# A change to a kernel

A Trainium2 kernel in raw Bass. Each change is traced through the code before it is run; then its result is given, and at the end why.

## The inputs

From the reference program:

~~~python
kernel_name = 'mk_xattn_ffn_d1_seqx_r4_e65c50'
~~~

The reference program's inputs, by name, type and shape:

~~~text
x: float32 [4, 512, 512]
fside_BxS2xS2_0: float32 [4, 512, 512]
ctx_1024: float32 [4, 512, 256]
L0_ffn_router_w: float32 [512, 8]
L0_ffn_gate_proj: float32 [8, 512, 256]
L0_ffn_up_proj: float32 [8, 512, 256]
L0_ffn_down_proj: float32 [8, 256, 512]
~~~

## The kernel

This version passes the check below. Parts that the changes do not touch are left out, as marked.

~~~python
from contextlib import ExitStack
from functools import partial
import concourse.bass as bass
from concourse import mybir
F32 = mybir.dt.float32
F16 = mybir.dt.float16
BF16 = mybir.dt.bfloat16
I32 = mybir.dt.int32
ALU = mybir.AluOpType
ACT = mybir.ActivationFunctionType
AX = mybir.AxisListType
P = 128
LN_EPS = 1e-5
EPS = 1e-6
QMAX = 127.0
ROUND = 12582912.0
X_SCALE = 256.0
A_SCALE = 16.0
# ... lines 19 to 43 stand in the diff
def ahead(stage):
    return 2 if stage in TWO_AHEAD else 1 if stage in ONE_AHEAD else 0
class Signals:
    def __init__(self, nc, ctx):
        self.nc, self.ctx, self.made = nc, ctx, {}
    def __call__(self, name):
        if name not in self.made:
# ... lines 51 to 88 stand in the diff
    I = w2.shape[2]
    E, _, F = gate_w.shape
    J = T // P
    C = D // P
    IC = I // P
    FC = F // P
    NT = B * J
    N = B * T
    TOPK = 2
    TILES = (N * TOPK + E * (P - 1)) // P
    EPB = E // B
    PPB = 3 * EPB
    assert TILES % 2 == 1 and O1 == T == D and 2 * I == O1 and C * F == FC * D
    tokens_dram = nc.dram_tensor("tokens", (N + P, D), F32).ap()
    with ExitStack() as ctx:
        def sb(name, shape, dt):
            return ctx.enter_context(nc.sbuf_tensor(name, shape, dt))
        def ps(name):
            return ctx.enter_context(nc.psum_tensor(name, [P, 2, 512], F32))
        sem = Signals(nc, ctx)
        gu_hi = sb("gu_hi", [P, E, C, 2 * F], F16)
        gu_lo = sb("gu_lo", [P, E, C, 2 * F], BF16)
        dn_hi = sb("dn_hi", [P, E, FC, D], F16)
        dn_lo = sb("dn_lo", [P, E, FC, D], BF16)
        identf = sb("identf", [P, P], F32)
# ... lines 114 to 119 stand in the diff
        scatter_at = sb("scatter_at", [P, TILES], I32)
        slot_weight = sb("slot_weight", [P, TILES], F32)
        expert_at = sb("expert_at", [P, TILES], I32)
        scatter_after = sb("scatter_after", [P, TILES], I32)
        bank_t, bank_r, bank_q, bank_h = ps("bank_t"), ps("bank_r"), ps("bank_q"), ps("bank_h")
        hold_p = sb("hold_p", [P, TILES], F32)
        hold_v = sb("hold_v", [P, 1], F32)
        def hold(pool, i):
# ... lines 128 to 137 stand in the diff
            return part1.enter_context(nc.sbuf_tensor(name, shape, dt))
        x_in = tmp("x_in", [P, J, D], F32)
# ... lines 140 to 151 stand in the diff
        x1 = tmp("x1", [P, J, D], F32)
        xn2 = tmp("xn2", [P, J, D], F32)
        xn2T = tmp("xn2T", [P, 2, 2, D], F32)
        stage = tmp("stage", [P, 3, C * F], F32)
        stats = tmp("stats", [P, 2, J, 6], F32)
        mv = tmp("mv", [P, 2, J, 2], F32)
        rstd = tmp("rstd", [P, 2, J], F32)
        shift = tmp("shift", [P, 2, J], F32)
        amax = [tmp(f"amax{k}", [P, 2, n], F32) for k, n in ((0, C), (1, IC))]
        ratio = [tmp(f"ratio{k}", [P, n], F32) for k, n in ((0, C), (1, IC))]
        smooth = [tmp(f"smooth{k}", [P, 2, n], F32) for k, n in ((0, C), (1, IC))]
        rmax = tmp("rmax", [P, 2, 2, J], F32)
        scale = tmp("scale", [P, 2, 2, J], F32)
        inv = tmp("inv", [P, 2, 2, J], F32)
        x_dram = x.rearrange("b (p j) d -> b p j d", j=J)
        out_dram = out[0:N].rearrange("(b p j) d -> b p j d", b=B, j=J)
        tokens_out = tokens_dram[0:N].rearrange("(b p j) d -> b p j d", b=B, j=J)
        w1_dram = w1.rearrange("b (j p) d -> b p j d", p=P)
        w2_dram = w2.rearrange("b (j p) i -> b p j i", p=P)
        expert_dram = (gate_w.rearrange("e (c p) f -> e p c f", p=P), up_w.rearrange("e (c p) f -> e p c f", p=P),
                       down_w.rearrange("e (c p) d -> e p c d", p=P))
        def staged(m):
            return stage[:, m % 3].rearrange("p (c f) -> p c f", c=C if m % 3 < 2 else FC)
        def parts(b, m):
# ... lines 176 to 203 stand in the diff
        def _(sp):
            sp.dma_start(rw[:], router_w.rearrange("(c p) e -> p c e", p=P)).then_inc(sem("router_in"), 16)
# ... lines 206 to 234 stand in the diff
                   **{f"load expert {m}": partial(load_expert, m) for m in range(PPB)}})
            sp.wait_ge(sem("zeroed"), 1)
            sp.dma_start(tokens_dram[N:N + P], zeros[:]).then_inc(sem("pad_stored"), 16)
            sp.wait_ge(sem("router_in"), 16)
        @block.gpsimd
        def _(pool):
            pool.memset(identf[:], 0.0).then_inc(sem("blank"), 1)
# ... lines 242 to 274 stand in the diff
                    ring_h.emptied(pool, "product 2", j, b)
# ... lines 276 to 282 stand in the diff
        def _(dve):
            def moments(b, which, src, ready, per_batch):
                for j in range(J):
                    if j < per_batch:
                        dve.wait_ge(ready, upto(b, per_batch, j) * (16 if per_batch == 1 else 1))
# ... lines 288 to 328 stand in the diff
                    rows = slice(n * J // cuts, (n + 1) * J // cuts)
# ... lines 330 to 360 stand in the diff
                    ring_q.emptied(dve, "tokens B", 1, b - 1)
                for j in range(J):
                    bank = ring_h.empty(dve, "product 2", j, b)
# ... lines 364 to 384 stand in the diff
                act.wait_ge(sem(f"shift{which}"), upto(b, 1))
                for j in range(J):
                    act.activation(dst[:, j], src[:, j], ACT.Identity, bias=shift[:, which, j:j + 1],
# ... lines 388 to 408 stand in the diff
                        act.wait_ge(sem(f"inv{which}{side}"), upto(b, cuts, j * cuts // J))
                    ins = act.activation(t[:, j], t[:, j], ACT.Identity, bias=ROUND, scale=inv[:, which, side, j:j + 1])
# ... lines 411 to 417 stand in the diff
            def high(m, b):
# ... lines 419 to 429 stand in the diff
                    act.activation(xn2T[:, pair, j], bank, ACT.Copy).then_inc(ring_q.taken, 1)
# ... lines 431 to 457 stand in the diff
                for c in range(chunks):
                    bank = ring.fill(pe, stage, c, b)
# ... lines 460 to 481 stand in the diff
                        ins = pe.matmul(bank, lhs[:, c, j * P:(j + 1) * P], rhs[:, c], start=(c == 0), stop=(c == lhs.shape[1] - 1))
                    ins.then_inc(ring_h.filled, 1)
            def tokens(stage, pair, b):
                pe.wait_ge(sem("xn2_ready"), upto(b, J, 2 * pair + 1))
                for j in range(2):
                    bank = ring_q.fill(pe, stage, j, b)
                    for c in range(C):
                        ins = pe.transpose(bank[:, c * P:(c + 1) * P], xn2[:, 2 * pair + j, c * P:(c + 1) * P], identf[:])
                    ins.then_inc(ring_q.filled, 1)
# ... lines 491 to 498 left out
            def columns(stage, src, chunks, ready, per_batch):
                return partial(transposed, ring_t, stage, src, chunks, ready, per_batch)
            def quantised(stage, src, chunks, ready):
                return partial(transposed, ring_q, stage, src, chunks, ready, 1)
            def loaded(stage, src, chunks, ready):
                def run(b):
                    pe.wait_ge(ready, 16 * upto(b, 1))
                    for c in range(chunks):
                        bank = ring_t.fill(pe, stage, c, b)
                        for j in range(J):
                            ins = pe.transpose(bank[:, j * P:(j + 1) * P], src[:, j, c * P:(c + 1) * P], identf[:])
                        ins.then_inc(ring_t.filled, 1)
                return run
# ... lines 512 to 528 stand in the diff
        part1.close()
        K = TOPK
        XG = 4
        def buf(name, shape, dt=F32):
            return ctx.enter_context(nc.sbuf_tensor(name, shape, dt))
# ... lines 534 to 563 left out
        earlier = buf("earlier", [P, TILES, E])
        first_tile = buf("first_tile", [P, TILES])
        xg = buf("xg", [P, XG, D])
        xT = [buf(f"xT{k}", [P, 2, C, P], F16) for k in range(2)]
        gated = [buf(f"gated{k}", [P, F]) for k in range(2)]
        aT = [buf(f"aT{k}", [P, 2, FC, P], F16) for k in range(2)]
        with ExitStack() as sorting:
            number = sorting.enter_context(nc.sbuf_tensor("number", [P, P, K * NT], F16))
            in_lane = sorting.enter_context(nc.sbuf_tensor("in_lane", [P, P, K * NT], F16))
            in_tile = sorting.enter_context(nc.sbuf_tensor("in_tile", [P, TILES, K * NT], F16))
            packed = sorting.enter_context(nc.sbuf_tensor("packed", [P, 3, TILES, K * NT], F16))
        y = buf("y", [P, TILES, D])
        bank_x, bank_gu, bank_a, bank_y = bank_t, bank_r, bank_q, bank_h
# ... lines 577 to 609 left out
            pool.wait_ge(sem("tokens_stored"), 16 * B)
            for i in range(XG):
                gather(i)
            pool.wait_ge(sem("x1_stored"), 16 * B)
# ... lines 614 to 621 left out
        def _(dve):
# ... lines 623 to 683 left out
            then(dve.scalar_tensor_tensor(out=unused[:], in0=table[:, 0:TILES], scalar=0.0, in1=pad_row[:], op0=ALU.is_equal, op1=ALU.mult))
            then(dve.scalar_tensor_tensor(out=row_of_slot[:], in0=table[:, 0:TILES], scalar=-1.0, in1=unused[:], op0=ALU.add, op1=ALU.add))
            dve.tensor_scalar(gather_at[:], row_of_slot[:], float(N), None, ALU.min).then_inc(sem("gather_ready"), 1)
            dve.tensor_copy(scatter_at[:], row_of_slot[:]).then_inc(sem("scatter_ready"), 1)
            then(dve.tensor_tensor(slot_weight[:], table[:, TILES:2 * TILES], table[:, 2 * TILES:], ALU.add))
            dve.tensor_scalar(slot_weight[:], slot_weight[:], 1.0 / (C_SCALE * A_SCALE), None, ALU.mult).then_inc(sem("weights_ready"), 1)
            def x_low(i):
# ... lines 691 to 698 stand in the diff
                    dve.wait_ge(sem("y_filled"), i - 1)
                dve.tensor_tensor(aT[i % 2][:, 1].rearrange("p c t -> p (c t)"), bank_a[:, i % 2, 0:F],
                                  aT[i % 2][:, 0].rearrange("p c t -> p (c t)"), ALU.subtract).then_inc(sem("a_low"), 1)
            def up_times_gate(i):
                dve.wait_ge(sem("gate_done"), i + 1)
                dve.scalar_tensor_tensor(out=gated[i % 2][:], in0=bank_gu[:, i % 2, F:2 * F], scalar=A_SCALE / X_SCALE,
                                         in1=gated[i % 2][:], op0=ALU.mult, op1=ALU.mult).then_inc(sem("gu_taken"), 1)
# ... lines 706 to 714 left out
        def _(act):
            act.wait_ge(sem("shifted"), 1)
            act.activation(prob[:], work[:], ACT.Exp).then_inc(sem("exp_done"), 1)
            act.wait_ge(sem("exp_done"), 1)
            act.activation(gated[0][:, 0:1], identf[:, 0:1], ACT.Silu).then_inc(sem("warmed"), 1)
            act.wait_ge(sem("warmed"), 1)
            act.wait_ge(sem("weights_ready"), 1)
            def x_high(i):
# ... lines 723 to 729 stand in the diff
                    act.wait_ge(sem("a_filled"), i - 1)
                act.activation(gated[i % 2][:], bank_gu[:, i % 2, 0:F], ACT.Silu, scale=1.0 / X_SCALE).then_inc(sem("gate_done"), 1)
            def a_high(i):
                act.wait_ge(sem("a_filled"), i + 1)
                if i >= 2:
                    act.wait_ge(sem("y_filled"), i - 1)
                act.activation(aT[i % 2][:, 0].rearrange("p c t -> p (c t)"), bank_a[:, i % 2, 0:F], ACT.Copy).then_inc(sem("a_high"), 1)
# ... lines 737 to 772 left out
                    pe.wait_ge(sem("x_low"), i - 1)
# ... lines 774 to 778 left out
                    pe.wait_ge(sem("x_low"), i + 1)
# ... lines 780 to 834 left out
    B, T, D = arrays["in_x"].shape
    E = arrays["in_L0_ffn_router_w"].shape[1]
# ... lines 837 to 841 left out
~~~

## The check

Each version is built for the chip and then run in the instruction-level simulator with its race detector on. The run must end, and the outputs must be finite and agree with the reference within bounds. A version can fail by a data race, a semaphore race, a deadlock, NaN or inf, wrong values, a read of memory that it has not written, or a refusal by the build. The simulator fills memory that was never written with NaN and refuses most reads of bytes that still belong to an earlier tile. The race detector takes semaphore waits and drains, with what follows from them, as order. Queue order serves between TensorE's matmuls and transposes, except in the row-tile case below; on another engine it does not order a compute instruction's write after an earlier compute instruction's read, whatever the distance. It also counts as data races, when nothing orders them, two engines on one PSUM bank and 32-partition quadrant, reads included; two matmuls from different row tiles of one tiling mode into one bank and quadrant; and two Pool instructions in which different Q7 cores both read or both write the same 16 partitions, the cores being counted from each operand's start partition. A wait on an engine's compute instruction covers its earlier compute instructions. Most reads of SBUF or PSUM bytes last written under another tensor's name are refused, padding included.

## Change 1, to the kernel above

~~~diff
--- before.py
+++ after.py
@@ -19,25 +19,25 @@
 C_SCALE = 1024.0
 SP_ORDER = ["load x", "load expert 0", "load expert 1", "load w1", "store x1", "load expert 2", "load expert 3",
             "load expert 4", "store tokens", "load expert 5", "load x again", "load w2"]
-POOL_ORDER = ["deviation 2", "deviation 1", "low 0", "low 1", "root 2", "low 2", "root 1", "smooth w2", "low 3",
-              "smooth w1", "low 4", "residual", "low 5"]
-DVE_ORDER = ["moments 2", "moments 1", "shift 2", "product 1", "w2 columns", "gate times up", "shift 1", "a columns",
-             "ratio 2", "w1 columns", "smoothing 2", "x columns", "ratio 1", "smooth a", "smoothing 1", "a scales",
-             "smooth x", "w2 scales", "x scales", "w1 scales", "product 2"]
-ACT_ORDER = ["high 0", "high 1", "normalise 2", "silu", "tokens B", "normalise 1", "high 2", "tokens A",
+POOL_ORDER = ["deviation 2", "deviation 1", "low 0", "gate times up", "low 1", "root 2", "low 2", "root 1", "smooth w2",
+              "low 3", "smooth w1", "low 4", "residual", "low 5"]
+DVE_ORDER = ["moments 2", "moments 1", "gate", "w2 columns", "w1 columns", "a columns", "ratio 2", "x columns", "ratio 1",
+             "smoothing 2", "smooth a", "smoothing 1", "a scales", "smooth x", "w2 scales", "x scales", "w1 scales",
+             "product 2"]
+ACT_ORDER = ["high 0", "high 1", "normalise 2", "up and silu", "tokens B", "normalise 1", "high 2", "tokens A",
              "rows 2", "high 3", "rows 1", "a up", "high 4", "scores B", "high 5", "scores A", "w2 up", "a transposed",
              "w2 scale row", "w2 transposed", "x up", "w1 up", "x transposed", "w1 transposed", "w1 scale row"]
-PE_ORDER = ["product 1", "w2 columns", "tokens B", "a columns", "tokens A", "w1 columns", "x columns", "rows 2",
+PE_ORDER = ["product 1", "w2 columns", "w1 columns", "tokens B", "a columns", "tokens A", "x columns", "rows 2",
             "scores B", "rows 1", "scores A", "a transposed", "w2 scale row", "w2 transposed", "product 2", "x transposed",
             "w1 transposed", "w1 scale row"]
 TWO_AHEAD = {
     "load x", "load w1", "load w2", "load expert 0", "high 0", "low 0", "load expert 1", "high 1", "low 1",
     "load expert 2", "high 2", "low 2", "load expert 3", "high 3", "low 3", "load expert 4", "high 4", "low 4",
-    "load expert 5", "high 5", "low 5", "moments 1", "deviation 1", "shift 1", "normalise 1", "w1 columns",
+    "load expert 5", "high 5", "low 5", "moments 1", "deviation 1", "normalise 1", "w1 columns",
     "x columns", "ratio 1", "root 1", "smoothing 1", "rows 1", "smooth x", "x scales", "smooth w1",
     "w1 scales", "x up", "w1 up", "x transposed", "w1 transposed", "w1 scale row"}
 ONE_AHEAD = {
-    "load x again", "product 1", "silu", "gate times up", "a columns", "w2 columns", "ratio 2", "root 2",
+    "load x again", "product 1", "gate", "up and silu", "gate times up", "a columns", "w2 columns", "ratio 2", "root 2",
     "smoothing 2", "rows 2", "smooth a", "a scales", "smooth w2", "w2 scales", "a up", "w2 up", "a transposed",
     "w2 transposed", "w2 scale row", "product 2", "residual"}
 AHEAD = 2
@@ -51,38 +51,33 @@
             self.made[name] = self.ctx.enter_context(self.nc.semaphore(name))
         return self.made[name]
 class Ring:
-    def __init__(self, psum, filled, taken, batches, order, taker_orders, uses):
-        self.psum, self.filled, self.taken, self.batches, self.uses = psum, filled, taken, batches, uses
+    def __init__(self, banks, filled, taken, batches, order, taker_orders, uses):
+        self.banks, self.filled, self.taken, self.batches, self.uses = banks, filled, taken, batches, uses
         self.order = [name for name in order if name in uses]
-        assert sum(uses.values()) % 2 == 0
         for other in taker_orders:
             assert [name for name in other if name in uses] == self.order
-    def sum_of(self, names):
-        return sum(self.uses[name] for name in names)
     def before(self, stage, u, b):
         i = b - ahead(stage)
+        n = sum(self.uses[name] * min(max(i + ahead(name), 0), self.batches) for name in self.order)
         now = self.order[:self.order.index(stage)]
-        if isinstance(b, int):
-            n = sum(self.uses[name] * min(max(i + ahead(name), 0), self.batches) for name in self.order)
-            n += self.sum_of(name for name in now if 0 <= i + ahead(name) < self.batches) + u
-            return n, n % 2
-        ahead_of_it = sum(self.uses[name] * ahead(name) for name in self.order) + self.sum_of(now) + u
-        return i * self.sum_of(self.order) + ahead_of_it, ahead_of_it % 2
+        return n + sum(self.uses[name] for name in now if 0 <= i + ahead(name) < self.batches) + u
+    def bank(self, n):
+        return self.banks[n % len(self.banks)]
     def fill(self, pe, stage, u, b):
-        n, bank = self.before(stage, u, b)
-        if not (isinstance(n, int) and n < 2):
-            pe.wait_ge(self.taken, n - 1)
-        return self.psum[:, bank]
+        n = self.before(stage, u, b)
+        if n >= len(self.banks):
+            pe.wait_ge(self.taken, n - len(self.banks) + 1)
+        return self.bank(n)
     def empty(self, eng, stage, u, b):
-        n, bank = self.before(stage, u, b)
+        n = self.before(stage, u, b)
         eng.wait_ge(self.filled, n + 1)
-        return self.psum[:, bank]
+        return self.bank(n)
     def emptied(self, eng, stage, u, b):
-        eng.wait_ge(self.taken, self.before(stage, u, b)[0] + 1)
+        eng.wait_ge(self.taken, self.before(stage, u, b) + 1)
 def upto(b, per_batch, j=None):
     return b * per_batch + (per_batch if j is None else j + 1)
 def is_first(b):
-    return isinstance(b, int) and b == 0
+    return b == 0
 def block_kernel(nc, x, w1, w2, router_w, gate_w, up_w, down_w, out):
     B, T, D = x.shape
     O1 = w1.shape[1]
@@ -114,6 +109,8 @@
         below = sb("below", [P, P], BF16)
         onesb = sb("onesb", [P, P], BF16)
         power = sb("power", [P, 2, C], F32)
+        ones = sb("ones", [P, C], F32)
+        level = sb("level", [P, J], F32)
         rw = sb("rw", [P, C, E], F32)
         scores = sb("scores", [P, NT, E], F32)
         gather_at = sb("gather_at", [P, TILES], I32)
@@ -128,10 +125,6 @@
             pool.tensor_tensor(hold_p[:, i:i + 1], identf[:, 0:1], identf[:, 0:1], ALU.add)
         def spread(ap, shape, axis):
             return ap.unsqueeze(axis).to_broadcast(shape)
-        def at(t, b):
-            return t[:, b] if isinstance(b, int) else t[:, bass.ds(b, 1)].squeeze(1)
-        def row_of(t, b):
-            return t[b] if isinstance(b, int) else t[bass.ds(b, 1)].squeeze(0)
         zeros = sb("zeros", [P, D], F32)
         part1 = ExitStack()
         def tmp(name, shape, dt):
@@ -140,12 +133,13 @@
         w1_in = tmp("w1_in", [P, J, D], F32)
         w2_in = tmp("w2_in", [P, J, I], F32)
         xn = tmp("xn", [P, J, D], F32)
-        rows1 = tmp("rows1", [P, 3, D], F32)
+        row_s1 = tmp("row_s1", [P, D], F32)
+        row_w1 = tmp("row_w1", [P, O1], F32)
         h = tmp("h", [P, J, O1], F32)
         xqT = tmp("xqT", [P, C, T], BF16)
         wqT = tmp("wqT", [P, C, O1], BF16)
         av = tmp("av", [P, J, I], F32)
-        rows2 = tmp("rows2", [P, 2, I], F32)
+        row_s2 = tmp("row_s2", [P, I], F32)
         row_w2 = tmp("row_w2", [P, D], F32)
         aqT = tmp("aqT", [P, IC, T], BF16)
         dqT = tmp("dqT", [P, IC, D], BF16)
@@ -176,28 +170,28 @@
             e = b * EPB + m // 3
             if m % 3 < 2:
                 cols = slice(m % 3 * F, (m % 3 + 1) * F)
-                return at(gu_hi, e)[:, :, cols], at(gu_lo, e)[:, :, cols]
-            return at(dn_hi, e), at(dn_lo, e)
-        ring_t = Ring(bank_t, sem("t_filled"), sem("t_taken"), B, PE_ORDER, (DVE_ORDER,),
+                return gu_hi[:, e, :, cols], gu_lo[:, e, :, cols]
+            return dn_hi[:, e], dn_lo[:, e]
+        def banks(t):
+            return [t[:, 0], t[:, 1]]
+        ring_t = Ring(banks(bank_t), sem("t_filled"), sem("t_taken"), B, PE_ORDER, (DVE_ORDER,),
                       {"w1 columns": C, "x columns": C, "w2 columns": IC, "a columns": IC})
-        ring_r = Ring(bank_r, sem("r_filled"), sem("r_taken"), B, PE_ORDER, (ACT_ORDER,),
-                      {"rows 1": 2, "w1 scale row": 1, "rows 2": 2, "w2 scale row": 1})
-        ring_q = Ring(bank_q, sem("q_filled"), sem("q_taken"), B, PE_ORDER, (ACT_ORDER,),
+        ring_x = Ring([bank_r[:, 0]], sem("x_row_filled"), sem("x_row_taken"), B, PE_ORDER, (),
+                      {"rows 1": 1, "rows 2": 1, "w2 scale row": 1})
+        ring_w = Ring([bank_r[:, 1]], sem("w_row_filled"), sem("w_row_taken"), B, PE_ORDER, (ACT_ORDER,),
+                      {"rows 1": 1, "rows 2": 1, "w1 scale row": 1})
+        ring_q = Ring(banks(bank_q), sem("q_filled"), sem("q_taken"), B, PE_ORDER, (ACT_ORDER,),
                       {"x transposed": C, "w1 transposed": C, "a transposed": IC, "w2 transposed": IC,
                        "tokens A": 2, "tokens B": 2, "scores A": 1, "scores B": 1})
-        ring_h = Ring(bank_h, sem("h_filled"), sem("h_taken"), B, PE_ORDER, (DVE_ORDER,), {"product 1": J, "product 2": J})
+        ring_h = Ring(banks(bank_h), sem("h_filled"), sem("h_taken"), B, PE_ORDER, (), {"product 1": J, "product 2": J})
         def woven(eng, order, steps):
             assert set(order) == set(steps)
             def run(i):
                 for name in order:
                     b = i + ahead(name)
-                    if not isinstance(b, int) or 0 <= b < B:
+                    if 0 <= b < B:
                         steps[name](b)
-            for i in range(-AHEAD, 1):
-                run(i)
-            with eng.Fori(1, B - AHEAD) as i:
-                run(i)
-            for i in range(B - AHEAD, B):
+            for i in range(-AHEAD, B):
                 run(i)
         block = part1.enter_context(nc.Block())
         @block.sync
@@ -206,29 +200,29 @@
             def load_x(b):
                 if not is_first(b):
                     sp.wait_ge(sem("xn_ready"), upto(b, J) - J)
-                sp.dma_start(x_in[:], row_of(x_dram, b)).then_inc(sem("x_in"), 16)
+                sp.dma_start(x_in[:], x_dram[b]).then_inc(sem("x_in"), 16)
             def load_w1(b):
                 if not is_first(b):
-                    sp.wait_ge(ring_q.filled, ring_q.before("w1 transposed", C - 1, b - 1)[0] + 1)
-                sp.dma_start(w1_in[:], row_of(w1_dram, b)).then_inc(sem("w1_in"), 16)
+                    sp.wait_ge(ring_q.filled, ring_q.before("w1 transposed", C - 1, b - 1) + 1)
+                sp.dma_start(w1_in[:], w1_dram[b]).then_inc(sem("w1_in"), 16)
             def load_w2(b):
                 if not is_first(b):
-                    sp.wait_ge(ring_q.filled, ring_q.before("w2 transposed", IC - 1, b - 1)[0] + 1)
-                sp.dma_start(w2_in[:], row_of(w2_dram, b)).then_inc(sem("w2_in"), 16)
+                    sp.wait_ge(ring_q.filled, ring_q.before("w2 transposed", IC - 1, b - 1) + 1)
+                sp.dma_start(w2_in[:], w2_dram[b]).then_inc(sem("w2_in"), 16)
             def load_x_again(b):
                 if not is_first(b):
                     sp.wait_ge(sem("x1_stored"), 16 * (upto(b, 1) - 1))
-                sp.dma_start(x1[:], row_of(x_dram, b)).then_inc(sem("x_again"), 16)
+                sp.dma_start(x1[:], x_dram[b]).then_inc(sem("x_again"), 16)
             def load_expert(m, b):
                 if not (is_first(b) and m < 3):
                     sp.wait_ge(sem("lo_done"), upto(b, PPB, m) - 3)
-                sp.dma_start(staged(m), row_of(expert_dram[m % 3], b * EPB + m // 3)).then_inc(sem(f"stage_in{m % 3}"), 16)
+                sp.dma_start(staged(m), expert_dram[m % 3][b * EPB + m // 3]).then_inc(sem(f"stage_in{m % 3}"), 16)
             def store_x1(b):
                 sp.wait_ge(sem("x1_ready"), upto(b, J))
-                sp.dma_start(row_of(out_dram, b), x1[:]).then_inc(sem("x1_stored"), 16)
+                sp.dma_start(out_dram[b], x1[:]).then_inc(sem("x1_stored"), 16)
             def store_tokens(b):
                 sp.wait_ge(sem("xn2_ready"), upto(b, J))
-                sp.dma_start(row_of(tokens_out, b), xn2[:]).then_inc(sem("tokens_stored"), 16)
+                sp.dma_start(tokens_out[b], xn2[:]).then_inc(sem("tokens_stored"), 16)
             woven(sp, SP_ORDER,
                   {"load x": load_x, "load w1": load_w1, "load w2": load_w2, "load x again": load_x_again,
                    "store x1": store_x1, "store tokens": store_tokens,
@@ -242,33 +236,46 @@
             pool.memset(below[:], 1.0).then_inc(sem("blank"), 1)
             pool.memset(power[:, 0], -0.5).then_inc(sem("constants"), 1)
             pool.memset(power[:, 1], 0.5).then_inc(sem("constants"), 1)
+            pool.memset(ones[:], 1.0).then_inc(sem("constants"), 1)
+            pool.memset(level[:], 1.0 / QMAX).then_inc(sem("constants"), 1)
             pool.wait_ge(sem("blank"), 2)
             pool.affine_select(out=identf[:], in_=identf[:], compare_op=ALU.not_equal, fill=1.0, base=0,
                                pattern=[[-1, P]], channel_multiplier=1).then_inc(sem("constants"), 1)
             pool.affine_select(out=below[:], in_=below[:], compare_op=ALU.is_gt, fill=0.0, base=0,
                                pattern=[[1, P]], channel_multiplier=-1).then_inc(sem("constants"), 1)
-            pool.wait_ge(sem("constants"), 4)
+            pool.wait_ge(sem("constants"), 6)
             pool.memset(onesb[:], 1.0).then_inc(sem("constants"), 1)
             pool.memset(zeros[:], 0.0).then_inc(sem("zeroed"), 1)
             def low(m, b):
                 hi, lo = parts(b, m)
                 pool.wait_ge(sem("hi_done"), upto(b, PPB, m))
                 pool.tensor_tensor(lo, staged(m), hi, ALU.subtract).then_inc(sem("lo_done"), 1)
-            def root(out_ap, in_ap, which, ready, done, b):
-                pool.wait_ge(ready, upto(b, 1))
-                pool.tensor_tensor(out_ap, in_ap, power[:, which, 0:in_ap.shape[1]], ALU.pow).then_inc(done, 1)
             def deviation(which, b):
-                root(rstd[:, which], mv[:, which, :, 1], 0, sem(f"var{which}"), sem(f"rstd{which}"), b)
+                pool.wait_ge(sem(f"moments{which}"), upto(b, J))
+                pool.tensor_scalar(rstd[:, which], mv[:, which, :, 1], LN_EPS, None, ALU.add).then_inc(sem(f"rstd{which}"), 1)
+                pool.tensor_scalar(shift[:, which], mv[:, which, :, 0], -1.0, None, ALU.mult).then_inc(sem(f"rstd{which}"), 1)
+                pool.wait_ge(sem(f"rstd{which}"), upto(b, 3, 1))
+                pool.tensor_tensor(rstd[:, which], rstd[:, which], power[:, 0, 0:J], ALU.pow).then_inc(sem(f"rstd{which}"), 1)
+                pool.wait_ge(sem(f"rstd{which}"), upto(b, 3, 2))
+                pool.tensor_tensor(shift[:, which], shift[:, which], rstd[:, which], ALU.mult).then_inc(sem(f"shift{which}"), 1)
             def smoothing_root(which, b):
-                root(smooth[which][:, 1], ratio[which][:], 1, sem(f"ratio{which}"), sem(f"root{which}"), b)
+                pool.wait_ge(sem(f"ratio{which}"), upto(b, 1))
+                chunks = ratio[which].shape[1]
+                pool.tensor_tensor(smooth[which][:, 1], ratio[which][:], power[:, 1, 0:chunks], ALU.pow).then_inc(sem(f"root{which}"), 1)
+                pool.wait_ge(sem(f"root{which}"), upto(b, 2, 0))
+                pool.tensor_scalar(smooth[which][:, 1], smooth[which][:, 1], EPS, None, ALU.max).then_inc(sem(f"root{which}"), 1)
             def smooth_w1(b):
-                ring_r.emptied(pool, "rows 1", 1, b)
+                ring_w.emptied(pool, "rows 1", 0, b)
                 for j in range(0, J, J // 2):
                     rows = w1_in[:, j:j + J // 2]
-                    pool.tensor_tensor(rows, rows, spread(rows1[:, 1], [P, J // 2, D], 1), ALU.mult).then_inc(sem("ws_ready"), 1)
+                    pool.tensor_tensor(rows, rows, spread(row_s1[:], [P, J // 2, D], 1), ALU.mult).then_inc(sem("ws_ready"), 1)
             def smooth_w2(b):
-                ring_r.emptied(pool, "rows 2", 1, b)
-                pool.tensor_tensor(w2_in[:], w2_in[:], spread(rows2[:, 1], [P, J, I], 1), ALU.mult).then_inc(sem("ds_ready"), 1)
+                ring_w.emptied(pool, "rows 2", 0, b)
+                pool.tensor_tensor(w2_in[:], w2_in[:], spread(row_s2[:], [P, J, I], 1), ALU.mult).then_inc(sem("ds_ready"), 1)
+            def gate_times_up(b):
+                for j in range(0, J, 2):
+                    pool.wait_ge(sem("silu_done"), upto(b, J // 2, j // 2))
+                    pool.tensor_tensor(av[:, j:j + 2], h[:, j:j + 2, 0:I], h[:, j:j + 2, I:2 * I], ALU.mult).then_inc(sem("a_ready"), 1)
             def residual(b):
                 pool.wait_ge(sem("x_again"), 16 * upto(b, 1))
                 for j in range(J):
@@ -276,7 +283,7 @@
                     pool.tensor_tensor(x1[:, j], x1[:, j], xn2[:, j], ALU.add).then_inc(sem("x1_ready"), 1)
             woven(pool, POOL_ORDER,
                   {"deviation 1": partial(deviation, 0), "root 1": partial(smoothing_root, 0), "smooth w1": smooth_w1,
-                   "root 2": partial(smoothing_root, 1), "smooth w2": smooth_w2, "residual": residual,
+                   "root 2": partial(smoothing_root, 1), "gate times up": gate_times_up, "smooth w2": smooth_w2, "residual": residual,
                    "deviation 2": partial(deviation, 1),
                    **{f"low {m}": partial(low, m) for m in range(PPB)}})
         @block.vector
@@ -288,41 +295,38 @@
                     dve.bn_stats(stats[:, which, j], src[:, j]).then_inc(sem(f"stats{which}"), 1)
                 dve.wait_ge(sem(f"stats{which}"), upto(b, J))
                 dve.tensor_copy(hold_v[:], stats[:, which, 0, 0:1])
+                if not is_first(b):
+                    dve.wait_ge(sem(f"shift{which}"), upto(b, 1) - 1)
                 for j in range(J):
                     dve.bn_aggr(mv[:, which, j], stats[:, which, j]).then_inc(sem(f"moments{which}"), 1)
-                dve.wait_ge(sem(f"moments{which}"), upto(b, J))
-                dve.tensor_scalar(mv[:, which, :, 1], mv[:, which, :, 1], LN_EPS, None, ALU.add).then_inc(sem(f"var{which}"), 1)
-            def shift_of(which):
-                dve.scalar_tensor_tensor(out=shift[:, which], in0=mv[:, which, :, 0], scalar=-1.0, in1=rstd[:, which],
-                                         op0=ALU.mult, op1=ALU.mult).then_inc(sem(f"shift{which}"), 1)
-            def shift1(b):
-                dve.wait_ge(sem("rstd0"), upto(b, 1))
-                shift_of(0)
-            def shift2(b):
-                dve.wait_ge(sem("rstd1"), upto(b, 1))
-                dve.tensor_scalar(rstd[:, 1], rstd[:, 1], X_SCALE, None, ALU.mult).then_inc(sem("rstd1_scaled"), 1)
-                dve.wait_ge(sem("rstd1_scaled"), upto(b, 1))
-                shift_of(1)
             def column_max(stage, dst, chunks, b):
                 for c in range(chunks):
                     bank = ring_t.empty(dve, stage, c, b)
                     dve.tensor_reduce(dst[:, c:c + 1], bank, AX.X, ALU.max,
                                       apply_absolute_value=True).then_inc(ring_t.taken, 1)
-            def smoothing_ratio(which, last_stages, b):
+            def weight_columns(stage, which, chunks, b):
+                column_max(stage, amax[which][:, 1], chunks, b)
                 done = sem(f"clamped{which}")
-                for stage in last_stages:
-                    ring_t.emptied(dve, stage, amax[which].shape[2] - 1, b)
-                dve.tensor_scalar(amax[which][:], amax[which][:], EPS, None, ALU.max).then_inc(done, 1)
+                ring_t.emptied(dve, stage, chunks - 1, b)
+                dve.scalar_tensor_tensor(out=amax[which][:, 1], in0=amax[which][:, 1], scalar=EPS, in1=ones[:, 0:chunks],
+                                         op0=ALU.max, op1=ALU.mult).then_inc(done, 1)
                 dve.wait_ge(done, upto(b, 2, 0))
                 dve.reciprocal(ratio[which][:], amax[which][:, 1]).then_inc(done, 1)
+            def smoothing_ratio(which, stage, b):
+                done = sem(f"clamped{which}")
+                ring_t.emptied(dve, stage, amax[which].shape[2] - 1, b)
+                if which == 1:
+                    dve.tensor_tensor(amax[1][:, 0], amax[1][:, 0], scale[:, 0, 1, J // 2:], ALU.mult).then_inc(sem("a_max_scaled"), 1)
+                    dve.wait_ge(sem("a_max_scaled"), upto(b, 1))
                 dve.wait_ge(done, upto(b, 2, 1))
-                dve.tensor_tensor(ratio[which][:], ratio[which][:], amax[which][:, 0], ALU.mult).then_inc(sem(f"ratio{which}"), 1)
+                dve.scalar_tensor_tensor(out=ratio[which][:], in0=amax[which][:, 0], scalar=EPS, in1=ratio[which][:],
+                                         op0=ALU.max, op1=ALU.mult).then_inc(sem(f"ratio{which}"), 1)
             def smoothing(which, b):
-                done = sem(f"smooth{which}")
-                dve.wait_ge(sem(f"root{which}"), upto(b, 1))
-                dve.tensor_scalar(smooth[which][:, 1], smooth[which][:, 1], EPS, None, ALU.max).then_inc(done, 1)
-                dve.wait_ge(done, upto(b, 2, 0))
-                dve.reciprocal(smooth[which][:, 0], smooth[which][:, 1]).then_inc(done, 1)
+                dve.wait_ge(sem(f"root{which}"), upto(b, 2))
+                dve.reciprocal(smooth[which][:, 0], smooth[which][:, 1]).then_inc(sem(f"smooth{which}"), 1)
+                if which == 1:
+                    dve.wait_ge(sem("smooth1"), upto(b, 1))
+                    dve.tensor_tensor(smooth[1][:, 0], smooth[1][:, 0], scale[:, 0, 1, J // 2:], ALU.mult).then_inc(sem("a_smooth_scaled"), 1)
             def row_scales(which, side, src, ready, cuts, b):
                 done = sem(f"row_max{which}{side}")
                 for n in range(cuts):
@@ -330,31 +334,32 @@
                     dve.wait_ge(ready, upto(b, cuts, n))
                     dve.tensor_reduce(rmax[:, which, side, rows], src[:, rows], AX.X, ALU.max, apply_absolute_value=True).then_inc(done, 1)
                     dve.wait_ge(done, upto(b, 2 * cuts, 2 * n))
-                    dve.tensor_scalar(scale[:, which, side, rows], rmax[:, which, side, rows], EPS, 1.0 / QMAX, ALU.max,
-                                      ALU.mult).then_inc(done, 1)
+                    dve.scalar_tensor_tensor(out=scale[:, which, side, rows], in0=rmax[:, which, side, rows], scalar=EPS,
+                                             in1=level[:, rows], op0=ALU.max, op1=ALU.mult).then_inc(done, 1)
                     dve.wait_ge(done, upto(b, 2 * cuts, 2 * n + 1))
                     dve.reciprocal(inv[:, which, side, rows], scale[:, which, side, rows]).then_inc(sem(f"inv{which}{side}"), 1)
             def smooth_x(b):
-                ring_r.emptied(dve, "rows 1", 0, b)
+                row = ring_x.empty(dve, "rows 1", 0, b)
                 for j in range(0, J, J // 2):
                     rows = xn[:, j:j + J // 2]
-                    dve.tensor_tensor(rows, rows, spread(rows1[:, 0], [P, J // 2, D], 1), ALU.mult).then_inc(sem("xs_ready"), 1)
+                    dve.tensor_tensor(rows, rows, spread(row, [P, J // 2, D], 1), ALU.mult).then_inc(sem("xs_ready"), 1)
+                dve.wait_ge(sem("xs_ready"), upto(b, 2))
+                dve.sem_inc(ring_x.taken, 1)
             def smooth_a(b):
-                ring_r.emptied(dve, "rows 2", 0, b)
-                dve.tensor_tensor(av[:], av[:], spread(rows2[:, 0], [P, J, I], 1), ALU.mult).then_inc(sem("as_ready"), 1)
-            def product1(b):
-                ring_r.emptied(dve, "w1 scale row", 0, b)
-                if not is_first(b):
-                    dve.wait_ge(sem("silu_done"), upto(b, 1) - 1)
+                row = ring_x.empty(dve, "rows 2", 0, b)
+                dve.tensor_tensor(av[:], av[:], spread(row[:, 0:I], [P, J, I], 1), ALU.mult).then_inc(sem("as_ready"), 1)
+                dve.wait_ge(sem("as_ready"), upto(b, 1))
+                dve.sem_inc(ring_x.taken, 1)
+            def gate(b):
+                ring_w.emptied(dve, "w1 scale row", 0, b)
+                if not is_first(b):
+                    dve.wait_ge(sem("a_ready"), upto(b, J // 2) - J // 2)
                 for j in range(J):
                     bank = ring_h.empty(dve, "product 1", j, b)
-                    dve.scalar_tensor_tensor(out=h[:, j], in0=bank, scalar=scale[:, 0, 0, j:j + 1], in1=rows1[:, 2],
-                                             op0=ALU.mult, op1=ALU.mult).then_inc(ring_h.taken, 1)
-            def gate_times_up(b):
-                dve.wait_ge(sem("silu_done"), upto(b, 1))
-                dve.tensor_tensor(av[:], av[:], h[:, :, I:2 * I], ALU.mult).then_inc(sem("a_ready"), 1)
+                    dve.scalar_tensor_tensor(out=h[:, j, 0:I], in0=bank[:, 0:I], scalar=scale[:, 0, 0, j:j + 1], in1=row_w1[:, 0:I],
+                                             op0=ALU.mult, op1=ALU.mult).then_inc(sem("gate_scaled"), 1)
             def product2(b):
-                ring_r.emptied(dve, "w2 scale row", 0, b)
+                ring_x.emptied(dve, "w2 scale row", 0, b)
                 if not is_first(b):
                     dve.wait_ge(sem("tokens_stored"), 16 * (upto(b, 1) - 1))
                     ring_q.emptied(dve, "tokens A", 1, b - 1)
@@ -364,21 +369,21 @@
                     dve.scalar_tensor_tensor(out=xn2[:, j], in0=bank, scalar=scale[:, 1, 0, j:j + 1], in1=row_w2[:],
                                              op0=ALU.mult, op1=ALU.mult).then_inc(ring_h.taken, 1)
             woven(dve, DVE_ORDER,
-                  {"moments 1": lambda b: moments(b, 0, x_in, sem("x_in"), 1), "shift 1": shift1,
-                   "w1 columns": partial(column_max, "w1 columns", amax[0][:, 1], C),
+                  {"moments 1": lambda b: moments(b, 0, x_in, sem("x_in"), 1),
+                   "w1 columns": partial(weight_columns, "w1 columns", 0, C),
                    "x columns": partial(column_max, "x columns", amax[0][:, 0], C),
-                   "ratio 1": partial(smoothing_ratio, 0, ("w1 columns", "x columns")),
+                   "ratio 1": partial(smoothing_ratio, 0, "x columns"),
                    "smoothing 1": partial(smoothing, 0), "smooth x": smooth_x,
                    "x scales": partial(row_scales, 0, 0, xn[:], sem("xs_ready"), 2),
                    "w1 scales": partial(row_scales, 0, 1, w1_in[:], sem("ws_ready"), 2),
-                   "product 1": product1, "gate times up": gate_times_up,
-                   "w2 columns": partial(column_max, "w2 columns", amax[1][:, 1], IC),
+                   "gate": gate,
+                   "w2 columns": partial(weight_columns, "w2 columns", 1, IC),
                    "a columns": partial(column_max, "a columns", amax[1][:, 0], IC),
-                   "ratio 2": partial(smoothing_ratio, 1, ("w2 columns", "a columns")),
+                   "ratio 2": partial(smoothing_ratio, 1, "a columns"),
                    "smoothing 2": partial(smoothing, 1), "smooth a": smooth_a,
                    "a scales": partial(row_scales, 1, 0, av[:], sem("as_ready"), 1),
                    "w2 scales": partial(row_scales, 1, 1, w2_in[:], sem("ds_ready"), 1),
-                   "product 2": product2, "moments 2": lambda b: moments(b, 1, x1, sem("x1_ready"), J), "shift 2": shift2})
+                   "product 2": product2, "moments 2": lambda b: moments(b, 1, x1, sem("x1_ready"), J)})
         @block.scalar
         def _(act):
             def normalise(b, which, src, dst, done):
@@ -388,21 +393,23 @@
                                    scale=rstd[:, which, j:j + 1]).then_inc(done, 1)
             def normalise1(b):
                 if not is_first(b):
-                    act.wait_ge(ring_q.filled, ring_q.before("x transposed", C - 1, b - 1)[0] + 1)
+                    act.wait_ge(ring_q.filled, ring_q.before("x transposed", C - 1, b - 1) + 1)
                 normalise(b, 0, x_in, xn, sem("xn_ready"))
-            def take_row(stage, u, b, dst):
-                bank = ring_r.empty(act, stage, u, b)
-                act.activation(dst, bank[:, 0:dst.shape[1]], ACT.Copy).then_inc(ring_r.taken, 1)
-            def smoothing_rows(stage, users, dst, b):
-                if not is_first(b):
-                    for name, per_batch in users:
-                        act.wait_ge(sem(name), upto(b, per_batch) - per_batch)
-                take_row(stage, 0, b, dst[:, 0])
-                take_row(stage, 1, b, dst[:, 1])
-            def scale_row(stage, product, dst, b):
-                if not is_first(b):
-                    ring_h.emptied(act, product, J - 1, b - 1)
-                take_row(stage, 0, b, dst)
+            def take_row(ring, stage, b, dst):
+                bank = ring.empty(act, stage, 0, b)
+                act.activation(dst, bank[:, 0:dst.shape[1]], ACT.Copy).then_inc(ring.taken, 1)
+            def smoothing_row(stage, users, per_batch, dst, b):
+                if not is_first(b):
+                    act.wait_ge(sem(users), upto(b, per_batch) - per_batch)
+                take_row(ring_w, stage, b, dst)
+            def scale_row1(b):
+                if not is_first(b):
+                    act.wait_ge(sem("gate_scaled"), upto(b, J) - J)
+                take_row(ring_w, "w1 scale row", b, row_w1[:])
+            def scale_row2(b):
+                if not is_first(b):
+                    ring_h.emptied(act, "product 2", J - 1, b - 1)
+                take_row(ring_x, "w2 scale row", b, row_w2[:])
             def scale_up(which, side, t, cuts, done, b):
                 for j in range(J):
                     if j % (J // cuts) == 0:
@@ -411,7 +418,7 @@
                 ins.then_inc(done, 1)
             def take_transposed(stage, dst, chunks, product, b):
                 if not is_first(b):
-                    act.wait_ge(ring_h.filled, ring_h.before(product, J - 1, b - 1)[0] + 1)
+                    act.wait_ge(ring_h.filled, ring_h.before(product, J - 1, b - 1) + 1)
                 for c in range(chunks):
                     bank = ring_q.empty(act, stage, c, b)
                     act.activation(dst[:, c], bank, ACT.Identity, bias=-ROUND).then_inc(ring_q.taken, 1)
@@ -419,11 +426,16 @@
                 hi, _ = parts(b, m)
                 act.wait_ge(sem(f"stage_in{m % 3}"), 16 * upto(b, EPB, m // 3))
                 act.activation(hi, staged(m), ACT.Copy).then_inc(sem("hi_done"), 1)
-            def silu(b):
-                if not is_first(b):
-                    act.wait_ge(ring_q.filled, ring_q.before("a transposed", IC - 1, b - 1)[0] + 1)
-                ring_h.emptied(act, "product 1", J - 1, b)
-                act.activation(av[:], h[:, :, 0:I], ACT.Silu).then_inc(sem("silu_done"), 1)
+            def up_and_silu(b):
+                if not is_first(b):
+                    act.wait_ge(sem("a_ready"), upto(b, J // 2) - J // 2)
+                for j in range(0, J, 2):
+                    for k in range(j, j + 2):
+                        act.wait_ge(sem("gate_scaled"), upto(b, J, k))
+                        bank = ring_h.empty(act, "product 1", k, b)
+                        act.activation(h[:, k, I:2 * I], bank[:, I:2 * I], ACT.Identity,
+                                       scale=scale[:, 0, 0, k:k + 1]).then_inc(ring_h.taken, 1)
+                    act.activation(h[:, j:j + 2, 0:I], h[:, j:j + 2, 0:I], ACT.Silu).then_inc(sem("silu_done"), 1)
             def take_tokens(stage, pair, b):
                 for j in range(2):
                     bank = ring_q.empty(act, stage, j, b)
@@ -431,27 +443,26 @@
             def take_scores(stage, pair, b):
                 bank = ring_q.empty(act, stage, 0, b)
                 tile = b * J + 2 * pair
-                dst = scores[:, tile:tile + 2] if isinstance(b, int) else scores[:, bass.ds(tile, 2)]
-                act.activation(dst, bank[:, 0:2 * E].rearrange("p (j e) -> p j e", e=E), ACT.Copy,
-                               scale=1.0 / X_SCALE).then_inc(ring_q.taken, 1)
+                dst = scores[:, tile:tile + 2]
+                act.activation(dst, bank[:, 0:2 * E].rearrange("p (j e) -> p j e", e=E), ACT.Copy).then_inc(ring_q.taken, 1)
             woven(act, ACT_ORDER,
-                  {"normalise 1": normalise1, "rows 1": partial(smoothing_rows, "rows 1", (("xs_ready", 2), ("ws_ready", 2)), rows1),
+                  {"normalise 1": normalise1, "rows 1": partial(smoothing_row, "rows 1", "ws_ready", 2, row_s1[:]),
                    "x up": partial(scale_up, 0, 0, xn, 2, sem("xq_up")), "w1 up": partial(scale_up, 0, 1, w1_in, 2, sem("wq_up")),
                    "x transposed": partial(take_transposed, "x transposed", xqT, C, "product 1"),
                    "w1 transposed": partial(take_transposed, "w1 transposed", wqT, C, "product 1"),
-                   "w1 scale row": partial(scale_row, "w1 scale row", "product 1", rows1[:, 2]), "silu": silu,
-                   "rows 2": partial(smoothing_rows, "rows 2", (("as_ready", 1), ("ds_ready", 1)), rows2),
+                   "w1 scale row": scale_row1, "up and silu": up_and_silu,
+                   "rows 2": partial(smoothing_row, "rows 2", "ds_ready", 1, row_s2[:]),
                    "a up": partial(scale_up, 1, 0, av, 1, sem("aq_up")), "w2 up": partial(scale_up, 1, 1, w2_in, 1, sem("dq_up")),
                    "a transposed": partial(take_transposed, "a transposed", aqT, IC, "product 2"),
                    "w2 transposed": partial(take_transposed, "w2 transposed", dqT, IC, "product 2"),
-                   "w2 scale row": partial(scale_row, "w2 scale row", "product 2", row_w2[:]),
+                   "w2 scale row": scale_row2,
                    "normalise 2": lambda b: normalise(b, 1, x1, xn2, sem("xn2_ready")),
                    "tokens A": partial(take_tokens, "tokens A", 0), "tokens B": partial(take_tokens, "tokens B", 1),
                    "scores A": partial(take_scores, "scores A", 0), "scores B": partial(take_scores, "scores B", 1),
                    **{f"high {m}": partial(high, m) for m in range(PPB)}})
         @block.tensor
         def _(pe):
-            pe.wait_ge(sem("constants"), 4)
+            pe.wait_ge(sem("constants"), 6)
             pe.wait_ge(sem("router_in"), 16)
             def transposed(ring, stage, src, chunks, ready, per_batch, b):
                 pe.wait_ge(ready, upto(b, per_batch))
@@ -460,22 +471,29 @@
                     for j in range(J):
                         ins = pe.transpose(bank[:, j * P:(j + 1) * P], src[:, j, c * P:(c + 1) * P], identf[:])
                     ins.then_inc(ring.filled, 1)
-            def as_row(stage, u, b, columns):
-                bank = ring_r.fill(pe, stage, u, b)
+            def as_row(ring, stage, b, columns):
+                bank = ring.fill(pe, stage, 0, b)
                 n = columns.shape[1]
                 for c in range(n):
                     ins = pe.transpose(bank[:, c * P:(c + 1) * P], columns[:, c:c + 1].to_broadcast([P, P]), identf[:])
-                ins.then_inc(ring_r.filled, 1)
-            def smoothing_rows(stage, which, b):
-                pe.wait_ge(sem(f"smooth{which}"), upto(b, 2))
-                as_row(stage, 0, b, smooth[which][:, 0])
-                as_row(stage, 1, b, smooth[which][:, 1])
-            def scale_row(stage, which, cuts, b):
+                ins.then_inc(ring.filled, 1)
+            def rows1(b):
+                pe.wait_ge(sem("smooth0"), upto(b, 1))
+                as_row(ring_w, "rows 1", b, smooth[0][:, 1])
+                as_row(ring_x, "rows 1", b, smooth[0][:, 0])
+            def rows2(b):
+                pe.wait_ge(sem("a_smooth_scaled"), upto(b, 1))
+                as_row(ring_x, "rows 2", b, smooth[1][:, 0])
+                as_row(ring_w, "rows 2", b, smooth[1][:, 1])
+            def scale_row(ring, stage, which, cuts, b):
                 pe.wait_ge(sem(f"inv{which}1"), upto(b, cuts))
-                as_row(stage, 0, b, scale[:, which, 1])
+                as_row(ring, stage, b, scale[:, which, 1])
             def product(stage, lhs, rhs, sources, b):
                 for source in sources:
                     ring_q.emptied(pe, source, lhs.shape[1] - 1, b)
+                taken = ring_h.before(stage, 0, b)
+                if taken > 0:
+                    pe.wait_ge(ring_h.taken, taken)
                 for j in range(J):
                     bank = ring_h.fill(pe, stage, j, b)
                     for c in range(lhs.shape[1]):
@@ -512,17 +530,17 @@
             woven(pe, PE_ORDER,
                   {"w1 columns": loaded("w1 columns", w1_in, C, sem("w1_in")),
                    "x columns": columns("x columns", xn, C, sem("xn_ready"), J),
-                   "rows 1": partial(smoothing_rows, "rows 1", 0),
+                   "rows 1": rows1,
                    "x transposed": quantised("x transposed", xn, C, sem("xq_up")),
                    "w1 transposed": quantised("w1 transposed", w1_in, C, sem("wq_up")),
-                   "w1 scale row": partial(scale_row, "w1 scale row", 0, 2),
+                   "w1 scale row": partial(scale_row, ring_w, "w1 scale row", 0, 2),
                    "product 1": partial(product, "product 1", xqT, wqT, ("x transposed", "w1 transposed")),
                    "w2 columns": loaded("w2 columns", w2_in, IC, sem("w2_in")),
-                   "a columns": columns("a columns", av, IC, sem("a_ready"), 1),
-                   "rows 2": partial(smoothing_rows, "rows 2", 1),
+                   "a columns": columns("a columns", av, IC, sem("a_ready"), 2),
+                   "rows 2": rows2,
                    "a transposed": quantised("a transposed", av, IC, sem("aq_up")),
                    "w2 transposed": quantised("w2 transposed", w2_in, IC, sem("dq_up")),
-                   "w2 scale row": partial(scale_row, "w2 scale row", 1, 1),
+                   "w2 scale row": partial(scale_row, ring_x, "w2 scale row", 1, 1),
                    "product 2": partial(product, "product 2", aqT, dqT, ("a transposed", "w2 transposed")),
                    "tokens A": partial(tokens, "tokens A", 0), "tokens B": partial(tokens, "tokens B", 1),
                    "scores A": partial(router, "scores A", 0, "tokens A"), "scores B": partial(router, "scores B", 1, "tokens B")})
@@ -691,8 +709,9 @@
                 dve.wait_ge(sem("x_high"), i + 1)
                 if i >= 2:
                     dve.wait_ge(sem("gu_filled"), i - 1)
-                dve.tensor_tensor(xT[i % 2][:, 1].rearrange("p c t -> p (c t)"), bank_x[:, i % 2],
-                                  xT[i % 2][:, 0].rearrange("p c t -> p (c t)"), ALU.subtract).then_inc(sem("x_low"), 1)
+                dve.scalar_tensor_tensor(out=xT[i % 2][:, 1].rearrange("p c t -> p (c t)"), in0=bank_x[:, i % 2], scalar=X_SCALE,
+                                         in1=xT[i % 2][:, 0].rearrange("p c t -> p (c t)"), op0=ALU.mult,
+                                         op1=ALU.subtract).then_inc(sem("x_low"), 1)
             def a_low(i):
                 dve.wait_ge(sem("a_high"), i + 1)
                 if i >= 2:
@@ -723,7 +742,8 @@
                 act.wait_ge(sem("x_filled"), i + 1)
                 if i >= 2:
                     act.wait_ge(sem("gu_filled"), i - 1)
-                act.activation(xT[i % 2][:, 0].rearrange("p c t -> p (c t)"), bank_x[:, i % 2], ACT.Copy).then_inc(sem("x_high"), 1)
+                act.activation(xT[i % 2][:, 0].rearrange("p c t -> p (c t)"), bank_x[:, i % 2], ACT.Copy,
+                               scale=X_SCALE).then_inc(sem("x_high"), 1)
             def gate(i):
                 act.wait_ge(sem("gu_filled"), i + 1)
                 if i >= 2:
~~~

### Trace

1. The diff, in order.
 - Orders: the shift stages go; `product 1` on VectorE becomes `gate`; `silu` becomes `up and silu`; `gate times up` moves to Pool.
 - `Ring`: bank lists and Python-integer counts only; the dynamic loop is gone.
 - Buffers: `row_s1`, `row_w1`, `row_s2` replace `rows1`/`rows2`; `ones` and `level` are new.
 - Rings: `ring_r` splits into `ring_x` (bank 0 of `bank_r`) and `ring_w` (bank 1), one bank each.
 - SP: plain indexing.
 - Pool: six constants, deviation in four instructions, root clamped, half-wise gate product.
 - VectorE: early weight clamp, scaled a maxima, PSUM rows read directly, `gate`.
 - ScalarE: single rows, up half, scores unscaled.
 - TensorE: rows split, full-taken wait in `product`, a columns wait of 2.
 - Part 2: X_SCALE applied in x high and x low.

2. Order asserts. `ring_t` on both PE and VectorE: w2, w1, a, x columns. `ring_q` on both: tokens B, A, scores B, A, a, w2, x, w1 transposed. `ring_w` on PE and ScalarE: rows 2, rows 1, w1 scale row. VectorE has 18 names and 18 steps. These asserts hold.

3. Counts. At iteration i a stage has done `i + ahead(name)` batches, clamped to 0..B, plus earlier names of this iteration. For `ring_x` at i=-2 only rows 1 runs (b=0): n=0. At i=-1: rows 2 (b=0) n=1, rows 1 (b=1) n=2, w2 scale row (b=0) n=3. Each fill with n>=1 waits taken >= n, so the one bank is strictly serial.

4. Can different increments meet a wait on `ring_x.taken`? VectorE increments it for rows, ScalarE for the w2 row. Every fill waits for all earlier takes, and each taker waits for its fill, so the increments form one chain. `dve.sem_inc(ring_x.taken, 1)` follows `dve.wait_ge(sem("xs_ready"), upto(b, 2))`, so the increment does not outrun the PSUM reads; the Trainium skill's PSUM page warns about an increment on a sequencer instruction only where nothing waits for completion. Closed.

5. `ring_h.taken` also has two incrementers: ScalarE after product 1, VectorE after product 2. `pe.wait_ge(ring_h.taken, taken)` holds a stage until all earlier takes arrive. For b=0, product 1 takes reach 4, product 2 waits 4 then fills to 8; the next product 1 waits 8. No mixed increments.

6. PSUM sharing in product 1: VectorE reads bank k, increments `gate_scaled`; ScalarE waits `upto(b, J, k)` before reading that bank; PE refills bank k only after taken k+1. VectorE moving on to k+1 uses the other bank. No collision. The rows in `ring_x` and `ring_w` lie in different banks too.

7. The removed `silu` wait on "a transposed" of b-1 protected `av`. Can Pool now write `av` while PE still reads it? PE issues product 1(b) an iteration after a transposed(b-1), and its filled increment covers earlier PE work; ScalarE waits `ring_h.empty`, then `silu_done`, then Pool writes. That chain orders the write. ScalarE's a up and VectorE's reads precede the transpose.

8. `h`: `gate` and `up_and_silu` wait a_ready >= 2b, that is both halves of b-1 read. Silu j=0 waits gate_scaled for rows 0 and 1. Pool waits silu_done 2b+1 and 2b+2, which covers the up writes before it. PE a columns waits 2 per batch, J//2 with J=4. Consistent.

9. Values. The up half omits `row_w1`; columns I..2I belong to `scale[:, 0, 1, J // 2:]`, shape [P, 2], equal to IC. `amax[1][:, 0]` and `smooth[1][:, 0]` are multiplied by it, so the smoothed a is restored. Ratio 2 at b=i+1 reads w1 scales made in iteration i-1, and w1 scales for i+2 come later in iteration i. Is that VectorE overwrite ordered after smoothing 2's read? `a_smooth_scaled` leads to PE rows 2, then VectorE's `ring_x.empty` in smooth a. Ordered. ScalarE's reads of `scale[:, 0, 0]` precede VectorE's a columns through silu, Pool and PE.

10. Moments and deviation. Pool's rstd counts per batch are 3b+2, then 3b+3, and each in-place step waits for its sources. VectorE waits shift >= b before `bn_aggr` overwrites mv. The wait on `moments` is removed: may `bn_stats` overwrite stats still being read? For which=0, x_in(b) follows xn_ready(b-1), which follows shift, which followed Pool's wait on moments. For which=1, x1_ready(b) comes from Pool after deviation 2(b-1). Both are covered. ScalarE's reads of rstd and shift end before by the same chains.

11. Smoothing buffers. Root increments twice, smoothing waits 2b+2. Pool overwrites `smooth[:, 1]` after its own smooth w step waited for the `ring_w` take, so PE had read it. VectorE overwrites `smooth[:, 0]` after `ring_x.empty`. `ratio` is rewritten by the weight columns one iteration after smoothing waited on root. The clamp and reciprocal semaphore is waited at 2b+1 and 2b+2.

12. Constants: power twice, ones, level, identf, below make 6, and onesb is issued after the wait on 6. PE waits for 6, so VectorE's first read of `ones` follows `ring_t.filled`. `level` is also covered. Any wait on `constants` in part 2 lies in left-out lines; all seven increments are made in part 1.

13. X_SCALE: `rstd1` is no longer scaled, scores drop 1/X_SCALE, x high multiplies on ScalarE and x low computes `bank * X_SCALE - hi`. The expert inputs keep their scale; one PSUM tensor input each, legal.

14. Deadlock, steady iteration. PE product 1 needs ScalarE up, which follows high 0, high 1, normalise 2 (Pool deviation 2, from VectorE's first step). Pool gate times up needs silu; low 1 comes after. Loads: expert 3 needs low 0, expert 4 low 1, expert 5 low 2; all precede their high stages. PE rows 1 needs smooth a's take and smoothing 1, both before VectorE's smooth x. ScalarE rows 2 needs PE rows 2, needing smoothing 2, needing Pool root 2. PE w2 scale row needs smooth x's take. No cycle appears.

15. Forecast: a pass is likeliest. The riskiest new access is VectorE's direct PSUM row read against PE's refill, closed by the `xs_ready`/`as_ready` wait before `sem_inc`. The remaining doubt is a long transitive chain misread, which would show as a data race.

Verdict before the run: it passes the check (chance of passing: 83 in 100).

### Result

The version passed the check. It also gave the right result on a Trainium2 chip.

## Why change 1 passed

A near version failed with a data race:

~~~text
PsumBankConflict: PSUM bank conflict (core 0): Activation READ(bank_h) and the earlier DVE READ(bank_h) both use PSUM bank 6, partitions 0-31, and nothing orders them: the earlier instruction is DVE instruction #45 and engine Activation is only synchronized with DVE instructions through #35.
[cut]
~~~

From that version to this one (the hunks that bear on the fault; 3 others are left out):

~~~diff
--- before.py
+++ after.py
@@ -354,5 +358,5 @@
                     bank = ring_h.empty(dve, "product 1", j, b)
                     dve.scalar_tensor_tensor(out=h[:, j, 0:I], in0=bank[:, 0:I], scalar=scale[:, 0, 0, j:j + 1], in1=row_w1[:, 0:I],
-                                             op0=ALU.mult, op1=ALU.mult).then_inc(ring_h.taken, 1)
+                                             op0=ALU.mult, op1=ALU.mult).then_inc(sem("gate_scaled"), 1)
             def product2(b):
                 ring_x.emptied(dve, "w2 scale row", 0, b)
@@ -428,8 +432,8 @@
                 for j in range(0, J, 2):
                     for k in range(j, j + 2):
+                        act.wait_ge(sem("gate_scaled"), upto(b, J, k))
                         bank = ring_h.empty(act, "product 1", k, b)
                         act.activation(h[:, k, I:2 * I], bank[:, I:2 * I], ACT.Identity,
-                                       scale=scale[:, 0, 0, k:k + 1]).then_inc(sem("up_taken"), 1)
-                    ring_h.emptied(act, "product 1", j + 1, b)
+                                       scale=scale[:, 0, 0, k:k + 1]).then_inc(ring_h.taken, 1)
                     act.activation(h[:, j:j + 2, 0:I], h[:, j:j + 2, 0:I], ACT.Silu).then_inc(sem("silu_done"), 1)
             def take_tokens(stage, pair, b):
~~~

The place most easily broken is product 1, where VectorE and ScalarE read the same `bank_h` bank. In `gate`, VectorE scales `bank[:, 0:I]`. In `up_and_silu`, ScalarE scales `bank[:, I:2 * I]`. The columns are disjoint, but the bank and partitions are the same.

The check counts two engines on one PSUM bank and 32-partition quadrant as a race, reads included. The PSUM page likewise reports that ScalarE and VectorE reads collide on trn2, disjoint columns included.

Here `gate` ends with `.then_inc(sem("gate_scaled"), 1)`, and ScalarE runs `act.wait_ge(sem("gate_scaled"), upto(b, J, k))` before it reads bank k. ScalarE alone then increments `ring_h.taken`, so TensorE refills the bank only after both reads.

The near version had `gate` increment `ring_h.taken`, and ScalarE's read waited only through `ring_h.empty`, that is, for `filled`. Both readers were released by one fill. The message fits: an Activation READ and an earlier DVE READ of `bank_h`, bank 6, partitions 0-31, with DVE #45 unordered because Activation was synchronized only through #35. It does not name the source lines; the pair is likely `gate` and the up-half activation.

The trace in hindsight. The forecast was right. Step 6 decided it: it named the `gate_scaled` wait before ScalarE's read and the refill after `taken`, which is what separates this version from the near one. Recounted: with J = 4, product 1 takes reach 4 and product 2 waits for 4; VectorE has 18 names and 18 steps; `constants` reaches 6 before the wait and 7 in all.

Step 15 ranked the direct row read first; the run that failed broke at the shared `bank_h` read instead. The result settles for the simulator the long chains of steps 7 to 11 and the deadlock search of step 14, and the chip run gave the right result. Step 12 left any wait on `constants` in part 2 to left-out lines.

To carry over. When one PSUM bank's evacuation is split between VectorE and ScalarE, check that the second reader waits for the first reader's completion, not only for the bank's fill, even when their columns are disjoint.
